# Four-layer graph attention network with per-node normalisation over eight graphs

A Trainium2 kernel in raw Bass, and a series of changes to it. Each change is traced through the code, then its result is given.

The kernel runs eight graphs of 1024 nodes through two plain attention layers and two multi-head layers, and normalises every node's features after each layer. SP loads features and adjacency, PE multiplies into PSUM banks, ACT evacuates and exponentiates, the Vector engine masks, reduces and normalises, and Pool combines heads, computes `rstd` and stores the output. Shared SBUF buffers such as `mask`, `Z`, `mv`, `vare` and `PCf` are reused from layer to layer and graph to graph. Named semaphores count upward over the graph index `b`, and each wait names the total it needs, with an initial credit where the first graph has no predecessor. If a scan of the adjacency sets a flag, a second pass over all graphs runs a general path with `b` counting on from 8.

## The inputs

The reference program's inputs, by name, type and shape:

~~~text
x: float32 [8, 1024, 128]
adj: int32 [8, 1024, 1024]
L0_gnn_a: float32 [4, 128]
L1_gnn_a_0: float32 [128, 1]
L1_gnn_a_1: float32 [128, 1]
L1_gnn_a_2: float32 [128, 1]
L1_gnn_a_3: float32 [128, 1]
L2_gnn_W: float32 [128, 128]
L2_gnn_b: float32 [128]
L2_gnn_att_src: float32 [1, 4, 32]
L2_gnn_att_dst: float32 [1, 4, 32]
L3_gnn_W: float32 [8, 128, 16]
L3_gnn_a: float32 [8, 32, 1]
~~~

## The kernel

This version passes the check below. Parts that the changes do not touch are left out, as marked.

~~~python
import concourse.bass as bass
from concourse import mybir
from concourse.alu_op_type import AluOpType as ALU
from contextlib import ExitStack
F32 = mybir.dt.float32
BF16 = mybir.dt.bfloat16
I32 = mybir.dt.int32
ACT = mybir.ActivationFunctionType
AX = mybir.AxisListType
B, N, D = 8, 1024, 128
T = N // 128
HALF = N // 2
SLOPE = 0.2
DECAY = 0.1
EPS = 1e-5
BIG = 4.5e16
STEEP = 1e30
NP = 3
SCANNED = 2
CODED = 3
CREDIT = 1
class Steps:
    def __init__(self, eng, sem, base):
        self.eng, self.sem, self.base, self.n = eng, sem, base, 0
    def done(self, ins):
        ins.then_inc(self.sem, 1)
        self.n += 1
    def carry(self):
        self.eng.sem_inc(self.sem, 1)
        self.n += 1
    def wait(self):
        self.eng.wait_ge(self.sem, self.base + self.n)
class Heads:
    def __init__(self, layer, heads):
        self.layer, self.H, self.C = layer, heads, D // heads
        self.W = self.C + 1
        self.QCOL = D + heads
        self.cols = D + 2 * heads
L2, L3 = Heads(2, 4), Heads(3, 8)
CT = 2
CHUNKS = T // CT
MV_BEFORE = 3
MV_BETWEEN = 2
STEPPED = 6
def is_head(h, n):
    return isinstance(h, int) and h == n
def is_last(h, H):
    return isinstance(h, int) and h == H - 1
class AttentionSems:
    def __init__(self, sem, l):
        self.t_ready = sem(f"t_ready_{l}")
        self.xt_done = sem(f"xt_done_{l}")
        self.at_done = sem(f"at_done_{l}")
        self.s_ready = sem(f"s_ready_{l}")
# ... lines 55 to 104 left out
    def __init__(self, sem, l):
        self.kind_mask = sem(f"kind_mask_{l}")
        self.kind_ready = sem(f"kind_ready_{l}")
        self.kind_lift = sem(f"kind_lift_{l}")
        self.kind_sum = sem(f"kind_sum_{l}")
        self.kind_max = sem(f"kind_max_{l}")
# ... lines 111 to 129 left out
def each_head(eng, H, body):
    for pair in range(H // 2):
        with eng.Fori(0, 1):
            body(2 * pair, 0)
            body(2 * pair + 1, 1)
def build(nc, x, adj, a0, a10, a11, a12, a13, w2, b2, src2, dst2, w3, a3, out):
    ctx = ExitStack()
    with ctx:
        def sb(name, shape, dt=F32):
            return ctx.enter_context(nc.sbuf_tensor(name, shape, dt))
        def sem(name):
            return ctx.enter_context(nc.semaphore(name))
# ... lines 142 to 170 left out
        X = [sb("X0", [128, T, D]), sb("X1", [128, T, D]), sb("y_out", [128, T, D])]
        xT = sb("xT", [128, N])
        aT = sb("aT", [128, N])
        G = sb("G", [128, 2, T, N], BF16)
        scratch = G[:, :, :, :].rearrange("p a t n -> p (a t n)").bitcast(F32)
        E = [scratch[:, 0:N], scratch[:, N:2 * N]]
        P = [scratch[:, 2 * N:3 * N], scratch[:, 3 * N:4 * N]]
        PT = [scratch[:, 4 * N:5 * N], scratch[:, 5 * N:6 * N]]
        EK = scratch[:, 6 * N:7 * N]
        NK = scratch[:, 7 * N:7 * N + HALF].bitcast(BF16)
# ... lines 181 to 187 left out
        Z = sb("Z", [128, T, D])
# ... lines 189 to 192 left out
        XP = sb("XP", [128, T, 144])
# ... lines 194 to 196 left out
        QB = [sb("QB0", [128, N]), sb("QB1", [128, N])]
# ... lines 198 to 204 left out
        R = sb("R", [128, T, 8])
# ... lines 206 to 209 left out
        ZT, PX, PM = (parts_f[:, k * N:(k + 1) * N] for k in range(3))
        VG = UVf[:, 0:T * L3.W].rearrange("p (t c) -> p t c", t=T)
# ... lines 212 to 216 left out
        O = UVf[:, 0:N].rearrange("p (t c) -> p t c", t=T)
        OE = UVf[:, N:2 * N].rearrange("p (t c) -> p t c", t=T)
        rd = sb("rd", [128, T * 8])
        bank = [ctx.enter_context(nc.psum_tensor(f"bank{i}", [128, 2, HALF], F32)) for i in range(4)]
        SP = [bank[0][:, :, :].rearrange("p a n -> p (a n)"), bank[1][:, :, :].rearrange("p a n -> p (a n)")]
        PTP = bank[2][:, :, :].rearrange("p a n -> p (a n)")
# ... lines 223 to 225 left out
        OP = [bank[2][:, 0, :], bank[2][:, 1, :]]
        Q3 = bank[3][:, :, :].rearrange("p a n -> p (a n)")
        def views(L):
            W, H = L.W, L.H
            uv = UVf[:, 0:T * H * 2 * W].rearrange("p (t h k c) -> p t h k c", t=T, h=H, k=2)
            rs = RSf[:, 0:T * H * 2 * W].rearrange("p (t h k) -> p t h k", t=T, h=H)
            pc = PCf[:, 0:T * H * NP * 2 * W].rearrange("p (t h n k) -> p t h n k", t=T, h=H, n=NP)
            mvv = MVf[:, 0:T * H * W].rearrange("p (t h c) -> p t h c", t=T, h=H)
            tt = TTf[:, 0:T * H * 2 * W].rearrange("p (t h k) -> p t h k", t=T, h=H)
            return uv, rs, pc, mvv, tt
# ... lines 236 to 249 left out
        x_loaded = sem("x_loaded")
        x0_ready = sem("x0_ready")
        code_done = sem("code_done")
        neg_done = sem("neg_done")
        others_done = sem("others_done")
        rden_done = sem("rden_done")
        resid_done = sem("resid_done")
        stats_done = sem("stats_done")
        mv_done = sem("mv_done")
        ct_ready = sem("ct_ready")
        ct_evac = sem("ct_evac")
        out_stored = sem("out_stored")
        out_room = sem("out_room")
        wait_taken = sem("wait_taken")
        dve_steps = sem("dve_steps")
        DVE_PER = 256
        s01 = [AttentionSems(sem, l) for l in range(2)]
        s23 = {l: HeadsSems(sem, l) for l in (2, 3)}
        kind = KindSems(sem, "kinds")
        gen = GeneralSems(sem, 3)
        block = ctx.enter_context(nc.Block())
        x_v = x.rearrange("b (t p) d -> b p t d", p=128)
        out_v = out.rearrange("b (t p) d -> b p t d", p=128)
        adj_v = adj.rearrange("b (t p) n -> b p t n", p=128)
        n_weight_dmas = 13
        n_att_dmas = 24
        def combine(eng, L, b, h):
            s, H, C, W = s23[L.layer], L.H, L.C, L.W
            uv, rs, pc, mvv, tt = views(L)
            n = (H - 1) * b + h
            own = mvv[:, :, bass.ds(h, 1), :].rearrange("p t h c -> p t (h c)")
            tth = tt[:, :, bass.ds(h, 1), :].rearrange("p t h k -> p t (h k)")
            eng.wait_ge(s.mv_evac, T * (b + 1))
            eng.wait_ge(s.ac_done, 3 * b + 3)
            eng.wait_ge(s.o_evac, 2 * (H * b + h) + 2)
            eng.tensor_tensor(own, own, tth[:, :, W:2 * W], ALU.subtract).then_inc(s.combined, 1)
            eng.wait_ge(s.combined, 3 * n + 1)
            eng.tensor_tensor(own, own, R[:, :, bass.ds(h, 1)].to_broadcast([128, T, W]), ALU.mult)\
               .then_inc(s.combined, 1)
            eng.wait_ge(s.combined, 3 * n + 2)
            eng.tensor_tensor(own, own, tth[:, :, 0:W], ALU.add).then_inc(s.combined, 1)
        @block.sync
        def _(sp):
# ... lines 293 to 315 left out
            def load_x(b, g):
                sp.wait_ge(x0_ready, b + CREDIT)
                sp.sem_inc(wait_taken, 1)
                sp.dma_start(x_in[:, :, :], x_v[g]).then_inc(x_loaded, 16)
            def load_chunk(b, g, c):
                sp.wait_ge(code_done, T * b + CT * (c - 1) + CODED)
                sp.sem_inc(wait_taken, 1)
                sp.dma_start(adj_in[:, c % 2, :, :], adj_v[g, :, CT * c:CT * c + CT, :]).then_inc(adj_loaded[c % 2], 16)
            def rest(b, g, general):
                for c in range(2, CHUNKS):
                    load_chunk(b, g, c)
                if general:
                    for i in range(T):
                        if i == 0:
                            sp.wait_ge(gen.q_evac, L3.H * g + CREDIT)
                            sp.sem_inc(wait_taken, 1)
                            sp.wait_ge(s23[2].x_done, T * (b + 1))
                        else:
                            sp.wait_ge(gen.row_less, T * g + i)
                        sp.sem_inc(wait_taken, 1)
                        sp.dma_start(adj_row, adj_v[g, :, i, :]).then_inc(gen.row_loaded, 16)
            def graphs(base, general):
                with sp.Fori(0, B - 1) as g:
                    b = base + g if base else g
                    rest(b, g, general)
                    load_x(b + 1, g + 1)
                    load_chunk(b + 1, g + 1, 0)
                    load_chunk(b + 1, g + 1, 1)
                rest(base + B - 1, B - 1, general)
# ... lines 345 to 347 left out
            with sp.If(general != 0):
                with sp.Fori(0, B) as g:
                    for c in range(CHUNKS):
                        sp.wait_ge(scan_max, CHUNKS * g + c - 1 + SCANNED)
                        sp.sem_inc(wait_taken, 1)
                        sp.dma_start(adj_in[:, c % 2, :, :], adj_v[g, :, CT * c:CT * c + CT, :])\
                          .then_inc(scan_loaded[c % 2], 16)
                sp.wait_ge(scan_max, CHUNKS * B + SCANNED)
                load_x(B, 0)
                load_chunk(B, 0, 0)
                load_chunk(B, 0, 1)
                graphs(B, True)
            with sp.Else():
                sp.nop()
            sp.nop()
        @block.gpsimd
        def _(pool):
            pool.sem_inc(scan_max, SCANNED)
            pool.sem_inc(code_done, CODED)
            for s in (x0_ready, s23[3].t_ready, s23[3].x_done,
                      gen.q_evac, out_room, s23[2].o_ready, s23[3].o_ready):
                pool.sem_inc(s, CREDIT)
            pool.memset(att[2][:, :], 0.0).then_inc(att_zero, 1)
            pool.memset(att[3][:, :], 0.0).then_inc(att_zero, 1)
            pool.memset(identf[:, :], 0.0).then_inc(const_done, 1)
            pool.memset(identb[:, :], 0.0).then_inc(const_done, 1)
            pool.memset(ones[:, :], 1.0).then_inc(const_done, 1)
            pool.memset(neg_half[:, :], -0.5).then_inc(const_done, 1)
            pool.memset(exponent[:, :], -0.5).then_inc(const_done, 1)
            pool.memset(sel[:, :, :], 0.0).then_inc(const_done, 1)
            pool.memset(q_parts[:, :], 0.0).then_inc(const_done, 1)
            pool.wait_ge(const_done, 7)
            for n in range(NP):
# ... lines 381 to 384 left out
            for m in (identf, identb):
                pool.affine_select(out=m[:, :], in_=m[:, :], compare_op=ALU.not_equal, fill=1.0, base=0,
                                   pattern=[[-1, 128]], channel_multiplier=1).then_inc(ident_done, 1)
            def inverse_root(s, want, c0, c1):
                pool.wait_ge(s.var_ready, want)
                pool.tensor_tensor(rstd[:, c0:c1], vare[:, c0:c1], exponent[:, c0:c1], ALU.pow)\
                    .then_inc(s.rstd_ready, 1)
            def copy_x(b):
                pool.wait_ge(x_loaded, 16 * (b + 1))
                pool.wait_ge(s23[3].t_ready, 2 * b + CREDIT)
                pool.sem_inc(wait_taken, 1)
                pool.tensor_copy(X[0][:, :, :], x_in[:, :, :]).then_inc(x0_ready, 1)
            def combine_heads(L, b):
                with pool.Fori(0, L.H - 1) as h:
                    combine(pool, L, b, h)
                    pool.wait_ge(s23[L.layer].combined, 3 * ((L.H - 1) * b + h + 1))
                    pool.sem_inc(wait_taken, 1)
            def graph(b, g, last, general):
                for l in range(2):
                    for i in range(T):
                        inverse_root(s01[l], T * b + i + 1, i, i + 1)
                combine_heads(L2, b)
                for hf in range(2):
                    inverse_root(s23[2], 2 * b + hf + 1, T // 2 * hf, T // 2 * (hf + 1))
                if not last:
                    copy_x(b + 1)
                if not general:
                    combine_heads(L3, b)
                for hf in range(2):
                    inverse_root(s23[3], 2 * b + hf + 1, T // 2 * hf, T // 2 * (hf + 1))
                pool.wait_ge(s23[3].x_done, T * (b + 1) + CREDIT)
                pool.dma_start(out_v[g], X[2][:, :, :]).then_inc(out_stored, 16)
                pool.wait_ge(out_stored, 16 * (b + 1))
                pool.sem_inc(out_room, 1)
            def graphs(base, general):
                copy_x(base)
                with pool.Fori(0, B - 1) as g:
                    graph(base + g, g, False, general)
                graph(base + B - 1, B - 1, True, general)
            graphs(0, False)
            pool.wait_ge(flag_steps, 5)
            general = pool.value_load(flag[0:1, 0:1], min_val=0, max_val=1)
            with pool.If(general != 0):
                graphs(B, True)
            with pool.Else():
                pool.nop()
            pool.nop()
        @block.scalar
        def _(act):
            act.wait_ge(const_done, 7)
            act.wait_ge(weights_in, 16 * n_weight_dmas)
            def codes(b, tiles):
                for j in tiles:
                    act.wait_ge(ct_ready, T * b + j + 1)
                    act.activation(codeT[:, j, :], ct_ps[j % 2], ACT.Copy).then_inc(ct_evac, 1)
            def transposed(s, want, hf):
                act.wait_ge(s.t_ready, want)
                act.activation(xT[:, hf * HALF:(hf + 1) * HALF], SP[hf][:, 0:HALF], ACT.Copy).then_inc(s.xt_done, 1)
# ... lines 443 to 460 left out
                def expo(i):
                    act.wait_ge(s.nm_ready, T * b + i + 1)
                    if i >= 2:
                        act.wait_ge(s.pt_ready, T * b + i - 1)
                    act.activation(P[i % 2], E[i % 2], ACT.Exp, bias=nmax[:, i:i + 1],
                                   accum_out=den[:, i:i + 1]).then_inc(s.p_ready, 1)
# ... lines 467 to 479 left out
            def heads_layer(L, b, g, general):
# ... lines 481 to 484 left out
                def exponentials():
                    act.wait_ge(s.shift_done, b + 1)
                    act.activation(uv[:, :, :, 1, C], nkey[:, :, 0:H], ACT.Exp, scale=SLOPE).then_inc(s.ac_done, 1)
                    act.activation(uv[:, :, :, 0, C], nkey[:, :, 0:H], ACT.Exp).then_inc(s.ac_done, 1)
                    act.activation(R[:, :, 0:H], R[:, :, 0:H], ACT.Exp, scale=SLOPE - 1.0).then_inc(s.ac_done, 1)
                def cast(n, k):
                    act.wait_ge(s.uv_done if n == 0 else s.res1, 2 * b + 2 - k)
                    whole = uv[:, :, :, k, :] if n == 0 else rs[:, :, :, k * W:(k + 1) * W]
                    act.activation(pc[:, :, :, n, k * W:(k + 1) * W], whole, ACT.Copy)\
                       .then_inc(s.cast1 if n == 0 else s.cast2, 1)
                def query_high():
                    act.wait_ge(s.qr_ready, b + 1)
                    act.activation(q_parts[0:H, :], PTP[0:H, :], ACT.Copy).then_inc(s.q_hi, 1)
                def query_middle():
                    act.wait_ge(s.q_res, b + 1)
                    act.activation(q_mid[0:H, :], q_res[0:H, :], ACT.Copy).then_inc(s.q_mid, 1)
                    act.activation(q_parts[32:32 + H, :], q_res[0:H, :], ACT.Copy).then_inc(s.q_mid, 1)
                def steps(h, par, tiles):
                    for j in tiles:
                        act.activation(G[:, par, j, :], SP[par], ACT.Relu, scale=STEEP,
                                       bias=kbig[:, j, h:h + 1]).then_inc(s.relu_done, 1)
                def body(h, par):
                    act.wait_ge(s.qb_ready, (H + 1) * b + h + 1)
                    if is_head(h, 0):
                        act.wait_ge(s.kbig_done, b + 1)
                        steps(h, par, range(1))
                        for n in range(2):
                            cast(n, 1)
                            cast(n, 0)
                        steps(h, par, range(1, 4))
                        query_high()
                        steps(h, par, range(4, T))
                    elif is_head(h, 1):
                        steps(h, par, range(2))
                        query_middle()
                        steps(h, par, range(2, T))
                    else:
                        act.wait_ge(s.o_ready, 2 * (H * b + h - 1) + CREDIT)
                        steps(h, par, range(STEPPED))
                if l == 3 and general:
                    exponentials()
# ... lines 526 to 536 left out
                if l == 2 and not general:
                    act.wait_ge(s.o_ready, 2 * (H * b + H - 1) + CREDIT)
                    act.activation(squares, code[:, :, :].rearrange("p t n -> p (t n)"), ACT.Square,
                                   bias=neg_half[:, 0:1], accum_out=ksq[:, bass.ds(g, 1)]).then_inc(scan_sq, 1)
# ... lines 541 to 545 left out
            def general_weights(b, g):
# ... lines 547 to 551 left out
                with act.Fori(0, L3.H) as h:
                    n = L3.H * g + h
                    act.wait_ge(gen.q_ready, n + 1)
                    act.activation(QB[0][:, :], SP[0], ACT.Copy).then_inc(gen.q_evac, 1)
                    for j in range(T):
                        act.wait_ge(gen.z_done, T * n + j + 1)
                        act.activation(PX, ZT, ACT.Exp, bias=neg_most[:, 0:1]).then_inc(gen.p_exp, 1)
            def graphs(base, general):
                with act.Fori(0, B) as g:
                    b = base + g if base else g
                    with act.Fori(0, 1):
                        attention(0, b, g, general)
                    attention(1, b, g, general)
                    heads_layer(L2, b, g, general)
                    heads_layer(L3, b, g, general)
# ... lines 567 to 575 left out
        def _(dve):
# ... lines 577 to 589 left out
            def further_kinds(l, g, i):
                s, n = kind, 3 * (T * (2 * g + l) + i)
                for k in range(3):
                    dve.tensor_scalar(NK, code[:, i, :], float(k + 2), -BIG, ALU.not_equal, ALU.mult)\
                       .then_inc(s.kind_mask, 1)
                    dve.tensor_scalar(aK, xT[:, 128 * i:128 * i + 128], a01[:, 4 * l + k + 1:4 * l + k + 2], None,
                                      ALU.mult).then_inc(s.kind_mask, 1)
                    dve.wait_ge(s.kind_lift, n + k + 1)
                    dve.tensor_tensor(EK, SP[i % 2], EK, ALU.add).then_inc(s.kind_sum, 1)
# ... lines 599 to 602 left out
                dve.wait_ge(s.kind_mask, 7 * (T * (2 * g + l) + i + 1))
                dve.sem_inc(wait_taken, 1)
            def code_tile(b, i):
                c = i // CT
# ... lines 607 to 612 left out
            def mask_tile(b, j, st):
                dve.wait_ge(ct_evac, T * b + j + 1)
                dve.tensor_scalar(mask[:, j, :], codeT[:, j, :], 0.0, None, ALU.is_gt).then_inc(others_done, 1)
                dve.wait_ge(others_done, T * b + j + 1)
                own = mask[:, j, 128 * j:128 * j + 128]
                dve.tensor_tensor(own, own, identb[:, :], ALU.max).then_inc(s23[2].mask_done, 1)
            def attention(l, b, g, general, st):
                s = s01[l]
# ... lines 621 to 627 left out
                def row_max(i):
                    dve.wait_ge(s.lift_done, T * b + i + 1)
                    dve.sem_inc(wait_taken, 1)
                    dve.tensor_tensor_reduce(out=E[i % 2], in0=SP[i % 2], in1=E[i % 2], scale=1.0, scalar=-3e38,
                                             op0=ALU.add, op1=ALU.max, accum_out=rmax[:, i:i + 1])\
                       .then_inc(s.e_done, 1)
                    dve.wait_ge(s.e_done, T * b + i + 1)
                    if general:
                        dve.sem_inc(wait_taken, 1)
                        further_kinds(l, g, i)
                    dve.tensor_scalar(nmax[:, i:i + 1], rmax[:, i:i + 1], -1.0, None, ALU.mult)\
                       .then_inc(s.nm_ready, 1)
                def finish(i):
                    dve.wait_ge(s.pv_ready, T * b + i + 1)
                    dve.wait_ge(s.p_ready, T * b + i + 1)
                    m = T * (2 * b + l) + i + 1
                    dve.reciprocal(rden[:, i:i + 1], den[:, i:i + 1]).then_inc(rden_done, 1)
                    dve.wait_ge(rden_done, m)
                    dve.scalar_tensor_tensor(Z[:, i, :], ps_one[i % 2][:, 0:D], rden[:, i:i + 1],
                                             src[:, i, :], ALU.mult, ALU.add).then_inc(resid_done, 1)
                    dve.wait_ge(resid_done, m)
                    dve.bn_stats(stats[:, i, :], Z[:, i, :]).then_inc(stats_done, 1)
                    dve.wait_ge(stats_done, m)
                    dve.sem_inc(wait_taken, 1)
                    dve.bn_aggr(mv[:, i, :], stats[:, i, :]).then_inc(mv_done, 1)
                    dve.wait_ge(mv_done, m)
                    dve.tensor_scalar(vare[:, i:i + 1], mv[:, i, 1:2], EPS, None, ALU.add).then_inc(s.var_ready, 1)
                def normal(i):
                    dve.wait_ge(s.rstd_ready, T * b + i + 1)
                    dve.tensor_scalar(dst[:, i, :], Z[:, i, :], mv[:, i, 0:1], rstd[:, i:i + 1],
                                      ALU.subtract, ALU.mult).then_inc(s.x_done, 1)
                if l == 0:
                    code_tile(b, 0)
# ... lines 661 to 683 left out
            def general_heads(b, g, sums):
                s = s23[3]
                dve.wait_ge(s.mv_evac, T * (b + 1))
                dve.wait_ge(s.mask_done, T * (b + 1))
                for i in range(T):
                    dve.wait_ge(gen.row_loaded, 16 * (T * g + i + 1))
                    if i >= 1:
                        dve.wait_ge(gen.tw_done, T * g + i)
                    dve.tensor_scalar(ZT, adj_row, glob[:, 1:2], None, ALU.subtract).then_inc(gen.row_less, 1)
                    dve.wait_ge(gen.tw_ready, T * g + i + 1)
                    dve.tensor_copy(twT[:, :, 128 * i:128 * i + 128], PTP.rearrange("p (t n) -> p t n", t=T))\
                       .then_inc(gen.tw_evac, 1)
                dve.wait_ge(gen.tw_evac, T * (g + 1))
                dve.sem_inc(wait_taken, 1)
                with dve.Fori(0, L3.H) as h:
                    n = L3.H * g + h
                    dve.memset(VG[:, :, L3.C:L3.W], 1.0).then_inc(gen.values, 1)
                    dve.tensor_copy(VG[:, :, 0:L3.C], XP[:, :, bass.ds(L3.C * h, L3.C)]).then_inc(gen.values, 1)
                    dve.wait_ge(gen.q_evac, n + 1 + CREDIT)
                    dve.tensor_reduce(q_most[:, :], QB[0][:, :], AX.X, ALU.max).then_inc(gen.q_max, 1)
                    dve.wait_ge(gen.q_max, n + 1)
                    dve.tensor_scalar(neg_most[:, :], q_most[:, :], Mb[:, bass.ds(h, 1)], 0.0, ALU.add, ALU.max)\
                       .then_inc(gen.shift, 1)
                    dve.wait_ge(gen.shift, 2 * n + 1)
                    dve.tensor_scalar(neg_most[:, :], neg_most[:, :], -1.0, None, ALU.mult).then_inc(gen.shift, 1)
                    dve.wait_ge(gen.shift, 2 * n + 2)
                    for j in range(T):
# ... lines 711 to 713 left out
                        dve.wait_ge(gen.z_sum, m + 1)
                        dve.scalar_tensor_tensor(ZT, PM, SLOPE, PM, ALU.mult, ALU.max).then_inc(gen.z_leaky, 1)
                        dve.wait_ge(gen.z_leaky, m + 1)
                        dve.tensor_tensor(ZT, ZT, twT[:, j, :], ALU.mult).then_inc(gen.z_done, 1)
                        dve.wait_ge(gen.p_exp, m + 1)
                        dve.tensor_tensor(PM, PX, mask[:, j, :], ALU.mult).then_inc(gen.p_done, 1)
                        dve.wait_ge(gen.mm_done, m + 1)
                        part = PTP[:, 0:T * 32].rearrange("p (t c) -> p t c", t=T)[:, :, 0:L3.W]
                        whole = sums[:, :, bass.ds(h, 1), :].rearrange("p t h c -> p t (h c)")
                        if j == 0:
                            dve.tensor_copy(whole, part).then_inc(gen.acc_done, 1)
                        else:
                            dve.tensor_tensor(whole, whole, part, ALU.add).then_inc(gen.acc_done, 1)
                        dve.wait_ge(gen.acc_done, m + 1)
                    dve.sem_inc(wait_taken, 1)
            def heads_layer(L, b, g, general, st):
                s, H, C, W, l = s23[L.layer], L.H, L.C, L.W, L.layer
                uv, rs, pc, mvv, tt = views(L)
                src, dst = X[l - 2], X[l - 1]
                if l == 3:
                    for j in range(T):
                        own = slice(0, N) if general else slice(128 * j, 128 * j + 128)
                        dve.tensor_scalar(mask[:, j, own], codeT[:, j, own], 0.0, None, ALU.not_equal)\
                           .then_inc(s.mask_done, 1)
                kq = XP[:, :, D:D + 2 * H]
                key = XP[:, :, D:D + H]
                qry = XP[:, :, D + H:D + 2 * H]
                def projected(hf):
                    dve.wait_ge(s.pj_ready, 2 * b + hf + 1)
                    own = XP[:, 4 * hf:4 * hf + 4, 0:D]
                    ps = SP[hf][:, HALF:N].rearrange("p (t c) -> p t c", t=4)
                    if l == 2:
                        dve.tensor_tensor(own, ps, bias2[:, 0:D].unsqueeze(1).to_broadcast([128, 4, D]), ALU.add)\
                           .then_inc(s.xp_done, 1)
                    else:
                        dve.tensor_copy(own, ps).then_inc(s.xp_done, 1)
                projected(0)
                kq_ps = OP[0][:, 0:T * 2 * H].rearrange("p (t c) -> p t c", t=T)
# ... lines 752 to 771 left out
                else:
                    st.done(dve.tensor_scalar(kneg[:, :, 0:H], key, -1.0, None, ALU.mult))
                    dve.tensor_scalar(kbig[:, :, 0:H], key, STEEP, None, ALU.mult).then_inc(s.kbig_done, 1)
                dve.wait_ge(s.mb_ready, 2 * b + 2)
                st.done(dve.tensor_copy(Mb[:, 0:H], OP[1][:, 256:256 + H]))
# ... lines 777 to 780 left out
                st.wait()
                dve.tensor_scalar(R[:, :, 0:H], R[:, :, 0:H], 0.0, None, ALU.max).then_inc(s.shift_done, 1)
                projected(1)
                dve.wait_ge(s.xp_done, 2 * b + 2)
                def products(k):
                    dve.wait_ge(s.ac_done, 3 * b + 2 - k)
                    dve.tensor_tensor(uv[:, :, :, k, 0:C], XP[:, :, 0:D].rearrange("p t (h c) -> p t h c", h=H),
                                      uv[:, :, :, k, C:W].to_broadcast([128, T, H, C]), ALU.mult)\
                       .then_inc(s.uv_done, 1)
                def residue(k):
                    dve.wait_ge(s.uv_done, 2 * b + 2 - k)
                    dve.wait_ge(s.cast1, 2 * b + 2 - k)
                    dve.tensor_tensor(rs[:, :, :, k * W:(k + 1) * W], uv[:, :, :, k, :],
                                      pc[:, :, :, 0, k * W:(k + 1) * W], ALU.subtract).then_inc(s.res1, 1)
                def last_part(k):
                    dve.wait_ge(s.res1, 2 * b + 2 - k)
                    dve.wait_ge(s.cast2, 2 * b + 2 - k)
                    dve.tensor_tensor(pc[:, :, :, 2, k * W:(k + 1) * W], rs[:, :, :, k * W:(k + 1) * W],
                                      pc[:, :, :, 1, k * W:(k + 1) * W], ALU.subtract).then_inc(s.parts_done, 1)
                def query_rest():
                    dve.wait_ge(s.qr_ready, b + 1)
                    dve.wait_ge(s.q_hi, b + 1)
                    dve.tensor_tensor(q_res[0:H, :], PTP[0:H, :], q_parts[0:H, :], ALU.subtract).then_inc(s.q_res, 1)
                def query_last():
                    dve.wait_ge(s.q_res, b + 1)
                    dve.wait_ge(s.q_mid, 2 * b + 2)
                    dve.tensor_tensor(q_parts[64:64 + H, :], q_res[0:H, :], q_mid[0:H, :], ALU.subtract)\
                       .then_inc(s.q_split, 1)
                def mask_sums(i):
                    dve.wait_ge(s.mv_ready, T * b + i + 1)
                    dve.tensor_copy(mvv[:, i, :, :], ps_proj[i % 2][:, 0:H * W].rearrange("p (h c) -> p h c", h=H))\
                       .then_inc(s.mv_evac, 1)
                def take(h, q):
                    dve.wait_ge(s.o_ready, 2 * (H * b + h) + q + 1 + CREDIT)
                    dve.tensor_copy(tt[:, 4 * q:4 * q + 4, h:h + 1, :].rearrange("p i h k -> p i (h k)"),
                                    OP[q][:, 0:8 * W].rearrange("p (i k) -> p i k", i=4)).then_inc(s.o_evac, 1)
                RELUS = 2 * T + STEPPED * (H - 2)
                def cut(h, par, j):
                    if is_head(h, 0) or is_head(h, 1):
                        n = T * h + j + 1
                    else:
                        n = 2 * T + STEPPED * (h - 2) + j + 1
                    dve.wait_ge(s.relu_done, RELUS * b + n)
                    dve.tensor_tensor(G[:, par, j, :], G[:, par, j, :], mask[:, j, :], ALU.min)\
                       .then_inc(s.g_ready, 1)
                def own_step(h, par, j):
                    dve.wait_ge(s.q3_ready, (H - 2) * b + h - 1)
                    dve.scalar_tensor_tensor(G[:, par, j, :], Q3, kneg[:, j, h:h + 1], mask[:, j, :],
                                             ALU.is_gt, ALU.mult).then_inc(s.g_ready, 1)
                def body(h, par):
                    if is_head(h, 0):
                        for step in (products, residue, last_part):
                            step(1)
                            step(0)
                        for j in range(4):
                            cut(h, par, j)
                        query_rest()
                        for j in range(4, T):
                            cut(h, par, j)
                        for i in range(MV_BEFORE):
                            mask_sums(i)
                    elif is_head(h, 1):
                        for j in range(4):
                            cut(h, par, j)
                        query_last()
                        for j in range(4, T):
                            cut(h, par, j)
                        for q in range(2):
                            take(h - 1, q)
                        for i in range(MV_BEFORE, MV_BEFORE + MV_BETWEEN):
                            mask_sums(i)
                    else:
                        if is_head(h, 2):
                            for j in range(STEPPED):
                                cut(h, par, j)
                            for i in range(MV_BEFORE + MV_BETWEEN, T):
                                mask_sums(i)
                        else:
                            dve.wait_ge(s.o_ready, 2 * (H * b + h - 1) + CREDIT)
                        for j in range(STEPPED, T):
                            own_step(h, par, j)
                        if not is_head(h, 2):
                            for j in range(STEPPED):
                                cut(h, par, j)
                        for q in range(2):
                            take(h - 1, q)
                    dve.sem_inc(wait_taken, 1)
                def fast():
                    dve.sem_inc(wait_taken, 1)
                    each_head(dve, H, body)
                def last_combined(hf):
# ... lines 872 to 898 left out
                def outputs(hf):
                    half = slice(4 * hf, 4 * hf + 4)
                    if not (l == 3 and general):
                        last_combined(hf)
                    st.wait()
                    st.done(dve.reciprocal(rdh[:, half, :], mvv[:, half, :, C]))
                    st.wait()
                    st.done(dve.tensor_tensor(O[:, half, :].rearrange("p t (h c) -> p t h c", h=H),
                                              mvv[:, half, :, 0:C],
                                              rdh[:, half, :].unsqueeze(3).to_broadcast([128, 4, H, C]), ALU.mult))
                    st.wait()
                    if l == 3:
                        dve.tensor_scalar(OE[:, half, :], O[:, half, :], 0.0, None, ALU.min).then_inc(s.neg_out, 1)
                        st.done(dve.tensor_scalar(O[:, half, :], O[:, half, :], 0.0, -1.0, ALU.max, ALU.add))
                def statistics(hf):
                    half = slice(4 * hf, 4 * hf + 4)
                    st.wait()
                    if l == 3:
                        dve.wait_ge(s.exp_out, 2 * b + hf + 1)
                        st.done(dve.tensor_tensor(O[:, half, :], O[:, half, :], OE[:, half, :], ALU.add))
                        st.wait()
                    st.done(dve.tensor_tensor(Z[:, half, :], O[:, half, :], src[:, half, :], ALU.add))
                    st.wait()
                    for i in range(4 * hf, 4 * hf + 4):
                        m = dve.bn_stats(stats[:, i, :], Z[:, i, :])
                    st.done(m)
                    st.wait()
                    st.carry()
                    for i in range(4 * hf, 4 * hf + 4):
                        m = dve.bn_aggr(mv[:, i, :], stats[:, i, :])
                    st.done(m)
                    st.wait()
                    dve.tensor_scalar(vare[:, half], mv[:, half, 1], EPS, None, ALU.add).then_inc(s.var_ready, 1)
                def normal(hf):
                    dve.wait_ge(s.rstd_ready, 2 * b + hf + 1)
                    if l == 3:
                        dve.wait_ge(out_room, b + CREDIT)
                    for i in range(4 * hf, 4 * hf + 4):
                        dve.tensor_scalar(dst[:, i, :], Z[:, i, :], mv[:, i, 0:1], rstd[:, i:i + 1],
                                          ALU.subtract, ALU.mult).then_inc(s.x_done, 1)
                outputs(0)
                statistics(0)
                outputs(1)
                normal(0)
                statistics(1)
                normal(1)
            def graphs(base, general):
                with dve.Fori(0, B) as g:
                    b = base + g if base else g
                    st = Steps(dve, dve_steps, DVE_PER * b)
                    attention(0, b, g, general, st)
                    attention(1, b, g, general, st)
                    heads_layer(L2, b, g, general, st)
                    heads_layer(L3, b, g, general, st)
                    dve.sem_inc(dve_steps, DVE_PER - st.n)
            def most(k, values):
                n = 5 * k
                dve.tensor_reduce(stat[:, k:k + 1], values, AX.X, ALU.max).then_inc(flag_steps, 1)
# ... lines 957 to 964 left out
            dve.wait_ge(flag_steps, 3)
            dve.tensor_scalar(glob[:, 0:1], glob[:, 0:1], T * N * 0.25, None, ALU.is_gt).then_inc(flag_steps, 1)
            dve.wait_ge(flag_steps, 4)
            dve.tensor_copy(flag[:, :], glob[:, 0:1]).then_inc(flag_steps, 1)
            dve.wait_ge(flag_steps, 5)
            general = dve.value_load(flag[0:1, 0:1], min_val=0, max_val=1)
            with dve.If(general != 0):
# ... lines 972 to 979 left out
                dve.wait_ge(flag_steps, 8)
                dve.sem_inc(wait_taken, 1)
                graphs(B, True)
            with dve.Else():
# ... lines 984 to 1051 left out
            def transposes(s, src, b, hf, done):
                for i in range(4 * hf, 4 * hf + 4):
                    if done is not None:
                        pe.wait_ge(done, T * b + i + 1)
                    mm = pe.transpose(SP[hf][:, 128 * (i % 4):128 * (i % 4) + 128], src[:, i, :], identf[:, :])
                mm.then_inc(s.t_ready, 1)
# ... lines 1058 to 1126 left out
                def first_query(h):
                    pe.wait_ge(s.xp_done, 2 * b + h + 1)
                    for n in range(2):
                        mm = pe.matmul(SP[h][:, n * HALF:(n + 1) * HALF], wq_rep[l][:, h, :],
                                       xT[:, n * HALF:(n + 1) * HALF], start=True, stop=True)
                    mm.then_inc(s.qb_ready, 1)
# ... lines 1133 to 1140 left out
                def spread_row(h, room, ready):
                    for n in range(2):
                        mm = pe.matmul(room[:, n * HALF:(n + 1) * HALF],
                                       sel[:, h:h + 1, :].rearrange("p h n -> p (h n)"),
                                       q_parts[:, n * HALF:(n + 1) * HALF], start=True, stop=True)
                    mm.then_inc(ready, 1)
                def query_row(h, par):
                    spread_row(h, SP[par], s.qb_ready)
# ... lines 1149 to 1161 left out
                def body(h, par):
                    if is_head(h, 0):
                        mask_products(range(MV_BEFORE))
                        pe.wait_ge(s.q_res, b + 1)
                        pe.wait_ge(s.parts_done, 2 * b + 2)
                    if not (is_head(h, 0) or is_head(h, 1) or is_head(h, 2) or is_last(h, H)):
                        pe.wait_ge(s.g_ready, T * (H * b + h) + T - STEPPED)
                        spread_row(h + 1, Q3, s.q3_ready)
                    pe.wait_ge(s.g_ready, T * (H * b + h + 1))
                    if is_head(h, 2) and not is_last(h, H):
                        spread_row(h + 1, Q3, s.q3_ready)
                    if not is_head(h, 0) and not is_last(h, H):
                        query_row(h + 2, par)
                    for i in range(T):
                        if i % 4 == 0 and not is_head(h, 0):
                            pe.wait_ge(s.o_evac, 2 * (H * b + h - 1) + i // 4 + 1)
                        for j in range(T):
                            for n in range(NP):
                                mm = pe.matmul(OP[i // 4][:, 2 * W * (i % 4):2 * W * (i % 4 + 1)],
                                               G[:, par, j, 128 * i:128 * i + 128],
                                               pc[:, j, h:h + 1, n, :].rearrange("p h k -> p (h k)"),
                                               start=(j == 0 and n == 0), stop=(j == T - 1 and n == NP - 1))
                        if i % 4 == 3:
                            mm.then_inc(s.o_ready, 1)
                    if is_head(h, 0):
                        pe.wait_ge(s.q_mid, 2 * b + 2)
                        pe.wait_ge(s.q_split, b + 1)
                        query_row(2, par)
                        mask_products(range(MV_BEFORE, MV_BEFORE + MV_BETWEEN))
                    if is_head(h, 1):
                        mask_products(range(MV_BEFORE + MV_BETWEEN, T))
                        pe.wait_ge(s.mv_evac, T * (b + 1))
                        spread_row(2, Q3, s.q3_ready)
# ... lines 1195 to 1199 left out
            def graphs(base, general):
                with pe.Fori(0, B) as g:
                    b = base + g if base else g
                    with pe.Fori(0, 1):
                        attention(0, b, g, general)
                    attention(1, b, g, general)
                    heads_layer(L2, b, g, general)
                    heads_layer(L3, b, g, general)
            def spread(k):
                pe.wait_ge(flag_steps, 5 * k + 2)
                pe.matmul(ps_one[0][:, 128 * k:128 * k + 128], srep[:, k, :], identf[:, :],
                          start=True, stop=True).then_inc(flag_rep, 1)
# ... lines 1212 to 1222 left out
_INS = ["x", "adj", "L0_gnn_a", "L1_gnn_a_0", "L1_gnn_a_1", "L1_gnn_a_2", "L1_gnn_a_3", "L2_gnn_W", "L2_gnn_b",
        "L2_gnn_att_src", "L2_gnn_att_dst", "L3_gnn_W", "L3_gnn_a"]
def kernel(**inputs):
# ... lines 1226 to 1231 left out
    for name in _INS:
        a = _np.ascontiguousarray(inputs[name])
        arrays[f"in_{name}_dram"] = a
        args.append(nc.dram_tensor(f"in_{name}_dram", a.shape, _mybir.dt.from_np(a.dtype), kind="ExternalInput").ap())
    out = nc.dram_tensor("out_dram", (B, N, D), F32, kind="ExternalOutput").ap()
# ... lines 1237 to 1240 left out
~~~

## The check

Each version is built for the chip and then run in the instruction-level simulator with its race detector on. The run must end, and the outputs must be finite and agree with the reference within bounds. A version can fail by a data race (a PSUM bank conflict among them), a semaphore race, a deadlock, NaN or inf, wrong values, a read of memory that it has not written, or a refusal by the build. The simulator fills memory that was never written with NaN and refuses most reads of bytes that still belong to an earlier tile.

## Change 1, to the kernel above

~~~diff
--- before.py
+++ after.py
@@ -39,7 +39,7 @@
 L2, L3 = Heads(2, 4), Heads(3, 8)
 CT = 2
 CHUNKS = T // CT
-MV_BEFORE = 3
+MV_BEFORE = 5
 MV_BETWEEN = 2
 STEPPED = 6
 def is_head(h, n):
@@ -259,7 +259,6 @@
         ct_ready = sem("ct_ready")
         ct_evac = sem("ct_evac")
         out_stored = sem("out_stored")
-        out_room = sem("out_room")
         wait_taken = sem("wait_taken")
         dve_steps = sem("dve_steps")
         DVE_PER = 256
@@ -365,7 +364,7 @@
             pool.sem_inc(scan_max, SCANNED)
             pool.sem_inc(code_done, CODED)
             for s in (x0_ready, s23[3].t_ready, s23[3].x_done,
-                      gen.q_evac, out_room, s23[2].o_ready, s23[3].o_ready):
+                      gen.q_evac, s23[2].o_ready, s23[3].o_ready):
                 pool.sem_inc(s, CREDIT)
             pool.memset(att[2][:, :], 0.0).then_inc(att_zero, 1)
             pool.memset(att[3][:, :], 0.0).then_inc(att_zero, 1)
@@ -412,10 +411,14 @@
                     combine_heads(L3, b)
                 for hf in range(2):
                     inverse_root(s23[3], 2 * b + hf + 1, T // 2 * hf, T // 2 * (hf + 1))
+                    pool.wait_ge(s23[3].rstd_ready, 2 * b + hf + 1)
+                    pool.sem_inc(wait_taken, 1)
+                    for i in range(4 * hf, 4 * hf + 4):
+                        pool.tensor_scalar(X[2][:, i, :], Z[:, i, :], mv[:, i, 0:1], rstd[:, i:i + 1],
+                                           ALU.subtract, ALU.mult).then_inc(s23[3].x_done, 1)
                 pool.wait_ge(s23[3].x_done, T * (b + 1) + CREDIT)
                 pool.dma_start(out_v[g], X[2][:, :, :]).then_inc(out_stored, 16)
                 pool.wait_ge(out_stored, 16 * (b + 1))
-                pool.sem_inc(out_room, 1)
             def graphs(base, general):
                 copy_x(base)
                 with pool.Fori(0, B - 1) as g:
@@ -504,13 +507,15 @@
                         act.activation(G[:, par, j, :], SP[par], ACT.Relu, scale=STEEP,
                                        bias=kbig[:, j, h:h + 1]).then_inc(s.relu_done, 1)
                 def body(h, par):
+                    if is_head(h, 0):
+                        cast(0, 1)
+                        cast(0, 0)
                     act.wait_ge(s.qb_ready, (H + 1) * b + h + 1)
                     if is_head(h, 0):
                         act.wait_ge(s.kbig_done, b + 1)
                         steps(h, par, range(1))
-                        for n in range(2):
-                            cast(n, 1)
-                            cast(n, 0)
+                        cast(1, 1)
+                        cast(1, 0)
                         steps(h, par, range(1, 4))
                         query_high()
                         steps(h, par, range(4, T))
@@ -638,6 +643,8 @@
                     dve.tensor_scalar(nmax[:, i:i + 1], rmax[:, i:i + 1], -1.0, None, ALU.mult)\
                        .then_inc(s.nm_ready, 1)
                 def finish(i):
+                    if l == 0 and i == 0:
+                        dve.wait_ge(s23[3].x_done, T * b + CREDIT)
                     dve.wait_ge(s.pv_ready, T * b + i + 1)
                     dve.wait_ge(s.p_ready, T * b + i + 1)
                     m = T * (2 * b + l) + i + 1
@@ -730,11 +737,6 @@
                 s, H, C, W, l = s23[L.layer], L.H, L.C, L.W, L.layer
                 uv, rs, pc, mvv, tt = views(L)
                 src, dst = X[l - 2], X[l - 1]
-                if l == 3:
-                    for j in range(T):
-                        own = slice(0, N) if general else slice(128 * j, 128 * j + 128)
-                        dve.tensor_scalar(mask[:, j, own], codeT[:, j, own], 0.0, None, ALU.not_equal)\
-                           .then_inc(s.mask_done, 1)
                 kq = XP[:, :, D:D + 2 * H]
                 key = XP[:, :, D:D + H]
                 qry = XP[:, :, D + H:D + 2 * H]
@@ -834,11 +836,11 @@
                             step(0)
                         for j in range(4):
                             cut(h, par, j)
+                        mask_sums(0)
                         query_rest()
                         for j in range(4, T):
+                            mask_sums(j - 3)
                             cut(h, par, j)
-                        for i in range(MV_BEFORE):
-                            mask_sums(i)
                     elif is_head(h, 1):
                         for j in range(4):
                             cut(h, par, j)
@@ -931,17 +933,24 @@
                     dve.tensor_scalar(vare[:, half], mv[:, half, 1], EPS, None, ALU.add).then_inc(s.var_ready, 1)
                 def normal(hf):
                     dve.wait_ge(s.rstd_ready, 2 * b + hf + 1)
-                    if l == 3:
-                        dve.wait_ge(out_room, b + CREDIT)
                     for i in range(4 * hf, 4 * hf + 4):
                         dve.tensor_scalar(dst[:, i, :], Z[:, i, :], mv[:, i, 0:1], rstd[:, i:i + 1],
                                           ALU.subtract, ALU.mult).then_inc(s.x_done, 1)
+                def next_mask():
+                    for j in range(T):
+                        own = slice(0, N) if general else slice(128 * j, 128 * j + 128)
+                        dve.tensor_scalar(mask[:, j, own], codeT[:, j, own], 0.0, None, ALU.not_equal)\
+                           .then_inc(s23[3].mask_done, 1)
+                if l == 2:
+                    next_mask()
                 outputs(0)
                 statistics(0)
                 outputs(1)
-                normal(0)
+                if l == 2:
+                    normal(0)
                 statistics(1)
-                normal(1)
+                if l == 2:
+                    normal(1)
             def graphs(base, general):
                 with dve.Fori(0, B) as g:
                     b = base + g if base else g
~~~

The final layer-3 normalisation moves from the Vector engine to Pool, `out_room` goes, the layer-3 mask is built at layer 2's end, and casts and `mask_sums` are rescheduled. Two things are to be checked: whether all layer-2 reads of `mask` end before `next_mask` overwrites it, and whether Pool's reads of `Z` and `mv` end before the next graph's `finish` overwrites them.

`next_mask` writes `mask[:, j, own]` on the Vector engine. Layer 2's readers there are `cut` and `own_step`, each ending in `.then_inc(s.g_ready, 1)`, 8 per head and 32 per graph. For head 3, `body` issues `own_step` for `j` 6 and 7, `cut` for `j` 0 to 5, then `take(2, q)`. That `take` waits on head 2's `o_ready`, which PE raises behind `pe.wait_ge(s.g_ready, T * (H * b + h + 1))`, 24 in graph 0. Increments 25 to 32 are head 3's. `body` takes only head `h - 1`, `last_combined` is called from `outputs` after `next_mask()`, and `next_mask` opens directly on its writes. Head 3's `cut` reads are therefore unordered against them.

Pool raises `s23[3].x_done` after each read of `Z` and `mv`, 8 per graph on a credit of 1. `finish` waits for `T * b + CREDIT`, 9 in graph 1, so that place holds.

By the Trainium skill's Vector engine page, one intervening instruction removes the same-engine read-after-write hazard measured there; this is a write after a read, which that page does not measure, with several instructions between. What is broken is the check's rule: a data race on `mask`.

Verdict: it fails with a data race.

Result: the version failed with a data race.

~~~text
RaceCondition: Single-core race (core 0)
WRITE(mask) without proper synchronization with prior op READ(mask) which is DVE instruction #262, but this WRITE is only synchronized with DVE instructions through #259.
Prior Instruction I-3143 : DVE TensorTensor wait:S[relu_done_2]>=R[DVE_tmp_3140] out=[dt.bfloat16@G_set+8192:[[16384, 128], [1, 1024]]] in=[dt.bfloat16@G_set+8192:[[16384, 128], [1, 1024]], dt.bfloat16@mask_set:[[8192, 128], [1, 1024]]] op=AluOpType.min  update:S[g_ready_2]++1
[cut]
~~~

## Change 2, to the kernel above

~~~diff
--- before.py
+++ after.py
@@ -39,7 +39,7 @@
 L2, L3 = Heads(2, 4), Heads(3, 8)
 CT = 2
 CHUNKS = T // CT
-MV_BEFORE = 3
+MV_BEFORE = 5
 MV_BETWEEN = 2
 STEPPED = 6
 def is_head(h, n):
@@ -259,7 +259,6 @@
         ct_ready = sem("ct_ready")
         ct_evac = sem("ct_evac")
         out_stored = sem("out_stored")
-        out_room = sem("out_room")
         wait_taken = sem("wait_taken")
         dve_steps = sem("dve_steps")
         DVE_PER = 256
@@ -365,7 +364,7 @@
             pool.sem_inc(scan_max, SCANNED)
             pool.sem_inc(code_done, CODED)
             for s in (x0_ready, s23[3].t_ready, s23[3].x_done,
-                      gen.q_evac, out_room, s23[2].o_ready, s23[3].o_ready):
+                      gen.q_evac, s23[2].o_ready, s23[3].o_ready):
                 pool.sem_inc(s, CREDIT)
             pool.memset(att[2][:, :], 0.0).then_inc(att_zero, 1)
             pool.memset(att[3][:, :], 0.0).then_inc(att_zero, 1)
@@ -412,10 +411,13 @@
                     combine_heads(L3, b)
                 for hf in range(2):
                     inverse_root(s23[3], 2 * b + hf + 1, T // 2 * hf, T // 2 * (hf + 1))
+                    pool.wait_ge(s23[3].rstd_ready, 2 * b + hf + 1)
+                    for i in range(4 * hf, 4 * hf + 4):
+                        pool.tensor_scalar(X[2][:, i, :], Z[:, i, :], mv[:, i, 0:1], rstd[:, i:i + 1],
+                                           ALU.subtract, ALU.mult).then_inc(s23[3].x_done, 1)
                 pool.wait_ge(s23[3].x_done, T * (b + 1) + CREDIT)
                 pool.dma_start(out_v[g], X[2][:, :, :]).then_inc(out_stored, 16)
                 pool.wait_ge(out_stored, 16 * (b + 1))
-                pool.sem_inc(out_room, 1)
             def graphs(base, general):
                 copy_x(base)
                 with pool.Fori(0, B - 1) as g:
@@ -504,13 +506,15 @@
                         act.activation(G[:, par, j, :], SP[par], ACT.Relu, scale=STEEP,
                                        bias=kbig[:, j, h:h + 1]).then_inc(s.relu_done, 1)
                 def body(h, par):
+                    if is_head(h, 0):
+                        cast(0, 1)
+                        cast(0, 0)
                     act.wait_ge(s.qb_ready, (H + 1) * b + h + 1)
                     if is_head(h, 0):
                         act.wait_ge(s.kbig_done, b + 1)
                         steps(h, par, range(1))
-                        for n in range(2):
-                            cast(n, 1)
-                            cast(n, 0)
+                        cast(1, 1)
+                        cast(1, 0)
                         steps(h, par, range(1, 4))
                         query_high()
                         steps(h, par, range(4, T))
@@ -638,6 +642,8 @@
                     dve.tensor_scalar(nmax[:, i:i + 1], rmax[:, i:i + 1], -1.0, None, ALU.mult)\
                        .then_inc(s.nm_ready, 1)
                 def finish(i):
+                    if l == 0 and i == 0:
+                        dve.wait_ge(s23[3].x_done, T * b + CREDIT)
                     dve.wait_ge(s.pv_ready, T * b + i + 1)
                     dve.wait_ge(s.p_ready, T * b + i + 1)
                     m = T * (2 * b + l) + i + 1
@@ -730,11 +736,6 @@
                 s, H, C, W, l = s23[L.layer], L.H, L.C, L.W, L.layer
                 uv, rs, pc, mvv, tt = views(L)
                 src, dst = X[l - 2], X[l - 1]
-                if l == 3:
-                    for j in range(T):
-                        own = slice(0, N) if general else slice(128 * j, 128 * j + 128)
-                        dve.tensor_scalar(mask[:, j, own], codeT[:, j, own], 0.0, None, ALU.not_equal)\
-                           .then_inc(s.mask_done, 1)
                 kq = XP[:, :, D:D + 2 * H]
                 key = XP[:, :, D:D + H]
                 qry = XP[:, :, D + H:D + 2 * H]
@@ -834,11 +835,11 @@
                             step(0)
                         for j in range(4):
                             cut(h, par, j)
+                        mask_sums(0)
                         query_rest()
                         for j in range(4, T):
+                            mask_sums(j - 3)
                             cut(h, par, j)
-                        for i in range(MV_BEFORE):
-                            mask_sums(i)
                     elif is_head(h, 1):
                         for j in range(4):
                             cut(h, par, j)
@@ -931,17 +932,24 @@
                     dve.tensor_scalar(vare[:, half], mv[:, half, 1], EPS, None, ALU.add).then_inc(s.var_ready, 1)
                 def normal(hf):
                     dve.wait_ge(s.rstd_ready, 2 * b + hf + 1)
-                    if l == 3:
-                        dve.wait_ge(out_room, b + CREDIT)
                     for i in range(4 * hf, 4 * hf + 4):
                         dve.tensor_scalar(dst[:, i, :], Z[:, i, :], mv[:, i, 0:1], rstd[:, i:i + 1],
                                           ALU.subtract, ALU.mult).then_inc(s.x_done, 1)
+                def next_mask():
+                    for j in range(T):
+                        own = slice(0, N) if general else slice(128 * j, 128 * j + 128)
+                        dve.tensor_scalar(mask[:, j, own], codeT[:, j, own], 0.0, None, ALU.not_equal)\
+                           .then_inc(s23[3].mask_done, 1)
+                if l == 2:
+                    next_mask()
                 outputs(0)
                 statistics(0)
                 outputs(1)
-                normal(0)
+                if l == 2:
+                    normal(0)
                 statistics(1)
-                normal(1)
+                if l == 2:
+                    normal(1)
             def graphs(base, general):
                 with dve.Fori(0, B) as g:
                     b = base + g if base else g
~~~

The final layer-3 normalisation moves from the Vector engine to Pool, `out_room` goes, the layer-3 mask is built at layer 2's end, and casts and `mask_sums` are rescheduled. Two things are to be checked: whether each of Pool's four `tensor_scalar` reads per half is ordered after the write of `rstd`, and whether the next graph's `finish` overwrites `Z` only after Pool's reads.

`inverse_root` writes four columns of `rstd` per half and ends in `.then_inc(s.rstd_ready, 1)`, two increments per graph. Pool's wait for `2 * b + hf + 1` names exactly that half's increment and stands before all four `tensor_scalar` instructions in Pool's program, so their reads follow the write. Each of them raises `s23[3].x_done` once. With the credit, `finish` in graph 1 waits for 8 + 1 = 9, so it writes `Z` only after all eight reads. Both places hold.

What remains is `next_mask`, which begins writing `mask` with no wait of its own. In layer 2, head 3's `cut` reads `mask[:, j, :]` and raises `g_ready`; with its two `own_step` calls that gives counts 25 to 32 in graph 0. The later `take(2, q)` waits on head 2's `o_ready`, behind PE's wait for 24. `last_combined` comes only inside `outputs`, after `next_mask()`.

The write thus has no semaphore behind head 3's reads. The stale same-engine reads measured on the Trainium skill's Vector engine page concern a read after a write, and are gone after one intervening instruction, so that page shows no harm to a chip here, but the check meets a data race on `mask`.

Verdict: it fails with a data race.

Result: the version failed with a data race.

~~~text
RaceCondition: Single-core race (core 0)
WRITE(mask) without proper synchronization with prior op READ(mask) which is DVE instruction #262, but this WRITE is only synchronized with DVE instructions through #259.
Prior Instruction I-3135 : DVE TensorTensor wait:S[relu_done_2]>=R[DVE_tmp_3132] out=[dt.bfloat16@G_set+8192:[[16384, 128], [1, 1024]]] in=[dt.bfloat16@G_set+8192:[[16384, 128], [1, 1024]], dt.bfloat16@mask_set:[[8192, 128], [1, 1024]]] op=AluOpType.min  update:S[g_ready_2]++1
[cut]
~~~

## Change 3, to the kernel above

~~~diff
--- before.py
+++ after.py
@@ -931,8 +931,6 @@
                     dve.tensor_scalar(vare[:, half], mv[:, half, 1], EPS, None, ALU.add).then_inc(s.var_ready, 1)
                 def normal(hf):
                     dve.wait_ge(s.rstd_ready, 2 * b + hf + 1)
-                    if l == 3:
-                        dve.wait_ge(out_room, b + CREDIT)
                     for i in range(4 * hf, 4 * hf + 4):
                         dve.tensor_scalar(dst[:, i, :], Z[:, i, :], mv[:, i, 0:1], rstd[:, i:i + 1],
                                           ALU.subtract, ALU.mult).then_inc(s.x_done, 1)
~~~

The change removes the wait on `out_room` that layer 3's `normal` made before writing its output. Two things are to be checked: whether `normal` writes `X[2]` only after the previous graph's store from `X[2]` has completed, and whether the remaining credit and increments of `out_room` leave every other wait's count correct.

In layer 3 `dst` is `X[2]`, and `normal(hf)` still opens with `dve.wait_ge(s.rstd_ready, 2 * b + hf + 1)`. Only Pool's `inverse_root` raises that semaphore, twice per graph, so graph `b` leaves it at `2 * b + 2`. Graph `b + 1` asks for `2 * b + 3`, which only that graph's own layer-3 `inverse_root` can supply. In Pool's program that instruction stands behind graph `b`'s `pool.dma_start(out_v[g], X[2][:, :, :])` and `pool.wait_ge(out_stored, 16 * (b + 1))`. By the Trainium skill's DMA page the full 16 means that all data has landed, so the store has finished reading `X[2]` before the next write. Graph 0 has no earlier store, and the second pass keeps counting from `b` = 8.

`out_room` is a semaphore of its own. It still receives its credit of 1 and one `pool.sem_inc(out_room, 1)` per graph, the same counts as earlier. An increment parks no engine, and the waits on `x_done`, `out_stored` and `rstd_ready` name other semaphores with unchanged totals. Order and counts both stand.

Verdict: it passes the check.

Result: the version passed the check.

## Change 4, on top of change 3

~~~diff
--- before.py
+++ after.py
@@ -39,7 +39,7 @@
 L2, L3 = Heads(2, 4), Heads(3, 8)
 CT = 2
 CHUNKS = T // CT
-MV_BEFORE = 3
+MV_BEFORE = 5
 MV_BETWEEN = 2
 STEPPED = 6
 def is_head(h, n):
@@ -259,7 +259,6 @@
         ct_ready = sem("ct_ready")
         ct_evac = sem("ct_evac")
         out_stored = sem("out_stored")
-        out_room = sem("out_room")
         wait_taken = sem("wait_taken")
         dve_steps = sem("dve_steps")
         DVE_PER = 256
@@ -365,7 +364,7 @@
             pool.sem_inc(scan_max, SCANNED)
             pool.sem_inc(code_done, CODED)
             for s in (x0_ready, s23[3].t_ready, s23[3].x_done,
-                      gen.q_evac, out_room, s23[2].o_ready, s23[3].o_ready):
+                      gen.q_evac, s23[2].o_ready, s23[3].o_ready):
                 pool.sem_inc(s, CREDIT)
             pool.memset(att[2][:, :], 0.0).then_inc(att_zero, 1)
             pool.memset(att[3][:, :], 0.0).then_inc(att_zero, 1)
@@ -412,10 +411,14 @@
                     combine_heads(L3, b)
                 for hf in range(2):
                     inverse_root(s23[3], 2 * b + hf + 1, T // 2 * hf, T // 2 * (hf + 1))
+                    pool.wait_ge(s23[3].rstd_ready, 2 * b + hf + 1)
+                    pool.sem_inc(wait_taken, 1)
+                    for i in range(4 * hf, 4 * hf + 4):
+                        pool.tensor_scalar(X[2][:, i, :], Z[:, i, :], mv[:, i, 0:1], rstd[:, i:i + 1],
+                                           ALU.subtract, ALU.mult).then_inc(s23[3].x_done, 1)
                 pool.wait_ge(s23[3].x_done, T * (b + 1) + CREDIT)
                 pool.dma_start(out_v[g], X[2][:, :, :]).then_inc(out_stored, 16)
                 pool.wait_ge(out_stored, 16 * (b + 1))
-                pool.sem_inc(out_room, 1)
             def graphs(base, general):
                 copy_x(base)
                 with pool.Fori(0, B - 1) as g:
@@ -504,13 +507,15 @@
                         act.activation(G[:, par, j, :], SP[par], ACT.Relu, scale=STEEP,
                                        bias=kbig[:, j, h:h + 1]).then_inc(s.relu_done, 1)
                 def body(h, par):
+                    if is_head(h, 0):
+                        cast(0, 1)
+                        cast(0, 0)
                     act.wait_ge(s.qb_ready, (H + 1) * b + h + 1)
                     if is_head(h, 0):
                         act.wait_ge(s.kbig_done, b + 1)
                         steps(h, par, range(1))
-                        for n in range(2):
-                            cast(n, 1)
-                            cast(n, 0)
+                        cast(1, 1)
+                        cast(1, 0)
                         steps(h, par, range(1, 4))
                         query_high()
                         steps(h, par, range(4, T))
@@ -730,11 +735,6 @@
                 s, H, C, W, l = s23[L.layer], L.H, L.C, L.W, L.layer
                 uv, rs, pc, mvv, tt = views(L)
                 src, dst = X[l - 2], X[l - 1]
-                if l == 3:
-                    for j in range(T):
-                        own = slice(0, N) if general else slice(128 * j, 128 * j + 128)
-                        dve.tensor_scalar(mask[:, j, own], codeT[:, j, own], 0.0, None, ALU.not_equal)\
-                           .then_inc(s.mask_done, 1)
                 kq = XP[:, :, D:D + 2 * H]
                 key = XP[:, :, D:D + H]
                 qry = XP[:, :, D + H:D + 2 * H]
@@ -834,11 +834,11 @@
                             step(0)
                         for j in range(4):
                             cut(h, par, j)
+                        mask_sums(0)
                         query_rest()
                         for j in range(4, T):
+                            mask_sums(j - 3)
                             cut(h, par, j)
-                        for i in range(MV_BEFORE):
-                            mask_sums(i)
                     elif is_head(h, 1):
                         for j in range(4):
                             cut(h, par, j)
@@ -934,12 +934,22 @@
                     for i in range(4 * hf, 4 * hf + 4):
                         dve.tensor_scalar(dst[:, i, :], Z[:, i, :], mv[:, i, 0:1], rstd[:, i:i + 1],
                                           ALU.subtract, ALU.mult).then_inc(s.x_done, 1)
+                def next_mask():
+                    dve.wait_ge(s.g_ready, T * H * (b + 1))
+                    for j in range(T):
+                        own = slice(0, N) if general else slice(128 * j, 128 * j + 128)
+                        dve.tensor_scalar(mask[:, j, own], codeT[:, j, own], 0.0, None, ALU.not_equal)\
+                           .then_inc(s23[3].mask_done, 1)
+                if l == 2:
+                    next_mask()
                 outputs(0)
                 statistics(0)
                 outputs(1)
-                normal(0)
+                if l == 2:
+                    normal(0)
                 statistics(1)
-                normal(1)
+                if l == 2:
+                    normal(1)
             def graphs(base, general):
                 with dve.Fori(0, B) as g:
                     b = base + g if base else g
~~~

Pool takes over the final layer-3 normalisation, the rest of `out_room` goes, the layer-3 mask is built at layer 2's end behind a `g_ready` wait, and casts and `mask_sums` are rescheduled. Two things are to be checked: whether `next_mask` overwrites `mask` only after its last layer-2 reader, and whether the next graph's `finish` writes `Z` and `mv` only after Pool's reads.

`next_mask` opens with `dve.wait_ge(s.g_ready, T * H * (b + 1))`, 32 in graph 0. `cut` and `own_step` raise `g_ready` 8 times in each of four heads, so 32 covers all of their reads of `mask`. `mask_sums(7)`, in head 2's `body`, has also waited for `mv_ready` at `T * b + 8`, so the sums over the mask are finished. That place holds.

Pool's new `tensor_scalar` instructions read `Z`, `mv` and `rstd` and raise `s23[3].x_done`, which Pool waits for before its store. In the version it starts from, `normal` with `l == 3` ran on the Vector engine and waited for `rstd_ready`; now it is called only for `l == 2`.

Graph 1's `finish(0)` waits for `pv_ready`, `p_ready` and `rden_done`, raised by other engines than Pool, and then writes `Z[:, 0, :]`. Its input came through `copy_x(b + 1)`, which Pool issues before its layer-3 reads. `normal(0)` of layer 0 does wait on Pool, but for a `rstd` computed from the `vare` that `finish(0)` writes later. `mv` is exposed too, but `Z` is written first: a data race on `Z`.

Verdict: it fails with a data race.

Result: the version failed with a data race.

~~~text
RaceCondition: Single-core race (core 0)
WRITE(Z) without proper synchronization with prior op READ(Z) which is Pool instruction #72, but this WRITE is only synchronized with Pool instructions through #70.
Prior Instruction I-647 :  PL TensorScalarPtr out=[dt.float32@y_out_set:[[1024, 128], [1, 128]]] in=[dt.float32@Z_set:[[1024, 128], [1, 128]], dt.float32@mv_set:[[16, 128], [1, 1]], dt.float32@rstd_set:[[8, 128], [1, 1]]] op0=AluOpType.subtract reverse0=False op1=AluOpType.mult reverse1=False apply_transpose=False is_tensor_scalar_addr=False is_scalar_tensor_tensor=False is_tensor_tensor_scan=False negate_second_output=False  update:S[x_done_3]++1
[cut]
~~~
